# A change to a kernel

A Trainium2 kernel in raw Bass. Each change is traced through the code before it is run; then its result is given, and at the end why.

## The inputs

From the reference program:

~~~python
kernel_name = 'mk_prb_d1_jaxref_r4_e54384'
_drawn_inputs = setup_inputs
def setup_inputs(seed: int=0):
    np.random.seed(seed)
    _w = jnp.asarray
    def _L0_attn_setup():
        import jax, jax.numpy as jnp
        import numpy as np
        NUM_HEADS = 16
        ROPE_BASE = 10000.0
        def _rotate_half(x):
            xr = x.reshape(*x.shape[:-1], -1, 2)
            x1, x2 = (xr[..., 0], xr[..., 1])
            return jnp.stack((-x2, x1), axis=-1).reshape(x.shape)
        def _rope(x):
            hd = x.shape[-1]
            n = x.shape[-2]
            inv_freq = 1.0 / ROPE_BASE ** (jnp.arange(0, hd, 2, dtype=jnp.float32) / hd)
            freqs = jnp.outer(jnp.arange(n, dtype=jnp.float32), inv_freq)
            freqs = jnp.repeat(freqs, 2, axis=-1)
            return x * jnp.cos(freqs) + _rotate_half(x) * jnp.sin(freqs)
        key = jax.random.key(seed)
        k0, k1, k2 = jax.random.split(key, 3)
        B, N, D = (2, 512, 256)
        X = jax.random.normal(k0, (B, N, D), jnp.float32)
        Wqkv = jax.random.normal(k1, (D, 3 * D), jnp.float32) * D ** (-0.5)
        Wout = jax.random.normal(k2, (D, D), jnp.float32) * D ** (-0.5)
        bout = jnp.zeros((D,), jnp.float32)
        return {'X': X, 'Wqkv': Wqkv, 'Wout': Wout, 'bout': bout}
    _L0_attn_in = _L0_attn_setup()
    def _L0_ffn_setup():
        import jax, jax.numpy as jnp
        import numpy as np
        NUM_TRUE = 8
        NUM_NULL = 2
        NUM_EXPERTS = NUM_TRUE + NUM_NULL
        TOP_K = 2
        key = jax.random.key(seed)
        k0, k1, k2 = jax.random.split(key, 3)
        B, S, D = (4, 512, 256)
        inputs = jax.random.normal(k0, (B, S, D), dtype=jnp.float32)
        gate_w = jax.random.normal(k1, (NUM_EXPERTS, D), dtype=jnp.float32) * 0.02
        gate_b = jnp.zeros((NUM_EXPERTS,), dtype=jnp.float32)
        expert_w = jax.random.normal(k2, (NUM_TRUE, D, D), dtype=jnp.float32) * 0.02
        expert_b = jnp.zeros((NUM_TRUE, D), dtype=jnp.float32)
        return {'inputs': inputs, 'gate_w': gate_w, 'gate_b': gate_b, 'expert_w': expert_w, 'expert_b': expert_b}
    _L0_ffn_in = _L0_ffn_setup()
    _d = {'L0_attn_X': _L0_attn_in['X'], 'L0_attn_Wqkv': _L0_attn_in['Wqkv'], 'L0_attn_Wout': _L0_attn_in['Wout'], 'L0_attn_bout': _L0_attn_in['bout'], 'L0_ffn_gate_w': _L0_ffn_in['gate_w'], 'L0_ffn_gate_b': _L0_ffn_in['gate_b'], 'L0_ffn_expert_w': _L0_ffn_in['expert_w'], 'L0_ffn_expert_b': _L0_ffn_in['expert_b']}
    _x0 = _d['L0_attn_X']
    _d['L0_attn_X'] = jax.random.normal(jax.random.fold_in(jax.random.key(seed), 1), (2, 2048, 256), dtype=_x0.dtype)
    del _x0
    return _d
def setup_inputs(seed=0):
    import zlib
    import numpy as np
    out = dict(_drawn_inputs(seed))
    spreads = {'L0_attn_bout': (0.0, 0.1), 'L0_ffn_gate_b': (0.0, 0.1), 'L0_ffn_expert_b': (0.0, 0.1)}
    factors = {}
    for name, (base, spread) in spreads.items():
        noise = np.random.default_rng([zlib.crc32(name.encode()), seed]).standard_normal(out[name].shape)
        drawn = base * np.exp(spread * noise) if base else spread * noise
        out[name] = jnp.asarray(drawn.astype(out[name].dtype))
    for name, factor in factors.items():
        out[name] = (out[name] * factor).astype(out[name].dtype)
    return out
~~~

## The kernel

This version passes the check below. Parts that the changes do not touch are left out, as marked.

~~~python
from contextlib import ExitStack
import numpy as np
import concourse.bass as bass
from concourse import mybir
ALU = mybir.AluOpType
ACT = mybir.ActivationFunctionType
AX = mybir.AxisListType
F32 = mybir.dt.float32
BF16 = mybir.dt.bfloat16
U32 = mybir.dt.uint32
P = 128
B, N, D = 2, 2048, 256
HEADS, HD = 16, 16
EXPERTS, GATES = 8, 10
EPS = 1e-5
SCALE = HD ** -0.5
KC = D // P
TT = N // P
TILES = B * TT
CH = 512
CT = CH // P
CHUNKS = N // CH
QKT = 2 * D // P
HG = 4
# ... lines 25 to 27 left out
BLOCKS = ((3, 0), (2, 1), (1, 2))
PR = sum(n for n, _ in BLOCKS) * HD
MR = 3
LOW = -3.0e38
ONE = 1
def project(nc, x, wqk, wvg, we, be, bout, gb, cos, sin, qk_s, v_s, acc):
    with ExitStack() as ctx:
        sb = lambda n, s, d=F32: ctx.enter_context(nc.sbuf_tensor(n, s, d))
        sems = []
        def sem(n):
            sems.append(ctx.enter_context(nc.semaphore(n)))
            return sems[-1]
        pair = lambda n: [sem(f"{n}{i}") for i in range(2)]
# ... lines 41 to 76 left out
        psT = ctx.enter_context(nc.psum_tensor("psT", [P, 2, CH], F32))
        psQ = ctx.enter_context(nc.psum_tensor("psQ", [P, 2, CH], F32))
        psM = ctx.enter_context(nc.psum_tensor("psM", [P, 2, CH], F32))
        psC = ctx.enter_context(nc.psum_tensor("psC", [P, CH], F32))
# ... lines 81 to 86 left out
        const = sem("const")
# ... lines 88 to 115 left out
        carrier = sem("carrier")
# ... lines 117 to 122 left out
        def _(sp):
# ... lines 124 to 174 left out
        def _(pool):
# ... lines 176 to 212 left out
        def _(act):
# ... lines 214 to 248 left out
        def _(dve):
# ... lines 250 to 257 left out
            def norm_b(base):
                for t in range(CT):
                    dve.wait_ge(dve_step, ONE + base + t + 1)
                    dve.sem_inc(carrier, 1)
                    ins = nc.vector.bn_aggr(mv[:, t, :], stat[:, t, :])
                ins.then_inc(stats, 1)
            def norm_c(s, b, base, before=None):
# ... lines 265 to 269 left out
                for t in range(CT):
                    ins = nc.vector.tensor_scalar(xn[b][:, t, :], xs[b][:, t, :], mv[:, t, 0:1], rstd[:, t:t + 1],
# ... lines 272 to 291 left out
            def gates_b(s, b, base):
# ... lines 293 to 324 left out
                dve.wait_ge(dve_step, ONE + base + 20)
# ... lines 326 to 328 left out
            def combine(s, b, t, base):
                dve.wait_ge(gate_c, ONE + s + 1)
                for n4 in range(EXPERTS // 2):
                    slot, uses = n4 % 2, (EXPERTS // 4) * (CT * s + t)
                    dve.wait_ge(moe_ps, ONE + (EXPERTS // 2) * (CT * s + t) + n4 + 1)
                    e = 2 * n4
                    if n4 > 0:
                        dve.wait_ge(dve_step, ONE + base + n4)
# ... lines 337 to 339 left out
                    if n4 == 0:
                        ins = nc.vector.tensor_scalar(odd[t % 2][:, :], psM[:, slot, D:2 * D],
                                                      c9[b][:, t, e + 1:e + 2], None, ALU.mult)
                    else:
                        dve.wait_ge(moe_read[1 - slot], ONE + uses + (n4 - 1) // 2 + 1)
                        ins = nc.vector.scalar_tensor_tensor(out=odd[t % 2][:, :], in0=psM[:, slot, D:2 * D],
                                                             scalar=c9[b][:, t, e + 1:e + 2], in1=odd[t % 2][:, :],
                                                             op0=ALU.mult, op1=ALU.add)
                    ins.then_inc(moe_read[slot], 1)
                dve.wait_ge(bias_ps, ONE + CT * s + t + 1)
                dve.wait_ge(moe_read[1], ONE + uses + EXPERTS // 4)
                nc.vector.tensor_tensor(odd[t % 2][:, :], psB[:, :], odd[t % 2][:, :], ALU.add
                                        ).then_inc(bias_read, 1)
                dve.wait_ge(dve_step, ONE + base + EXPERTS // 2)
                dve.wait_ge(bias_read, ONE + CT * s + t + 1)
                nc.vector.tensor_tensor(xs[b][:, t, :], xs[b][:, t, :], odd[t % 2][:, :], ALU.add).then_inc(acc_ok, 1)
            GA, GB, CB, NA, NCC = 2, 20, EXPERTS // 2, CT, 1
            FIRST = NA + NCC
            EACH = GA + GB + CT * CB + NA + NCC
            dve.wait_ge(const, ONE + 7)
# ... lines 360 to 363 left out
            def body(j, last):
                dve.wait_ge(trig_in, ONE + 32 * j + 32)
                for b in range(NB):
                    s = 2 * j + b
                    at = FIRST + EACH * s
                    more = not (last and b == 1)
# ... lines 370 to 377 left out
                    at = at + GA + GB
                    if more:
                        norm_a(j + b, 1 - b)
                        norm_b(at)
                        at = at + NA
                    combine(s, b, 0, at)
                    at = at + CB
                    if more:
                        norm_c(s + 1, 1 - b, at, before=s)
                        at = at + NCC
                    for t in range(1, CT):
                        combine(s, b, t, at)
                        at = at + CB
            with dve.Fori(0, CHUNKS - 1) as j:
                body(j, False)
            body(CHUNKS - 1, True)
        @block.tensor
        def _(pe):
            def transposes(s, b):
                pe.wait_ge(xn_ok, ONE + s + 1)
                for k in range(KC):
                    for t in range(CT):
                        ins = pe.transpose(psT[:, k, t * P:(t + 1) * P], xn[b][:, t, k * P:(k + 1) * P], ident[:, :])
                    ins.then_inc(xT_ps, 1)
            pe.wait_ge(const, ONE + 7)
            transposes(0, 0)
            pe.wait_ge(w_in, ONE + 48)
            def body(j, last):
                for b in range(NB):
                    s = 2 * j + b
                    pe.wait_ge(xT_ok, ONE + KC * s + KC)
                    for t in range(CT):
                        if t >= 2:
                            pe.wait_ge(vg_ok, ONE + CT * s + t - 1)
                        for k in range(KC):
                            ins = pe.matmul(psT[:, t % 2, 0:D + GATES], xnT[b][:, k, t * P:(t + 1) * P],
                                            wvg_sb[:, k, :], start=(k == 0), stop=(k == KC - 1))
                        ins.then_inc(vg_ps, 1)
                    for q in range(QKT):
                        pe.wait_ge(rope_ok[(q - 2) % QKT], ONE + s + q // 2)
                        for k in range(KC):
                            ins = pe.matmul(psQ[:, q % 2, :], wqk_sb[:, k, q * P:(q + 1) * P], xnT[b][:, k, :],
                                            start=(k == 0), stop=(k == KC - 1))
                        ins.then_inc(qk_ps, 1)
                    if b == 0:
                        pe.wait_ge(w2_in, ONE + 16 * (EXPERTS + 2))
                    for t in range(CT):
                        for n4 in range(EXPERTS // 2):
                            pe.wait_ge(moe_read[n4 % 2], ONE + (EXPERTS // 4) * (CT * s + t) + n4 // 2)
                            for k in range(KC):
                                ins = pe.matmul(psM[:, n4 % 2, :], xnT[b][:, k, t * P:(t + 1) * P],
                                                we_sb[:, k, n4 * 2 * D:(n4 + 1) * 2 * D],
                                                start=(k == 0), stop=(k == KC - 1))
                            ins.then_inc(moe_ps, 1)
                            if t == 0 and n4 == 1:
                                pe.wait_ge(gate_c, ONE + s + 1)
                                pe.wait_ge(cT_ok, ONE + s)
                                for u in range(CT):
                                    ins = pe.transpose(psC[0:EXPERTS + 1, u * P:(u + 1) * P], c9[b][:, u, :],
                                                       ident[:, :])
                                ins.then_inc(cT_ps, 1)
                        if t == 0:
                            pe.wait_ge(cT_ok, ONE + s + 1)
                        pe.wait_ge(bias_read, ONE + CT * s + t)
                        pe.matmul(psB[:, :], c9T[:, t * P:(t + 1) * P], be_sb[:, :], start=True, stop=True
                                  ).then_inc(bias_ps, 1)
                        if t == 1 and not (last and b == 1):
                            transposes(s + 1, 1 - b)
            with pe.Fori(0, CHUNKS - 1) as j:
                body(j, False)
            body(CHUNKS - 1, True)
def attend(nc, qk_s, v_s, on):
    with ExitStack() as ctx:
        sb = lambda n, s, d=F32: ctx.enter_context(nc.sbuf_tensor(n, s, d))
        sems = []
        def sem(n):
            sems.append(ctx.enter_context(nc.semaphore(n)))
            return sems[-1]
        pair = lambda n: [sem(f"{n}{i}") for i in range(2)]
        quarters = lambda n: [[sem(f"{n}{i}{c}") for c in range(CHUNKS)] for i in range(2)]
        Qs = [sb(f"Qs{i}", [PR + MR, CHUNKS, HG, CH], BF16) for i in range(2)]
# ... lines 459 to 466 stand in the diff
        nmp = sb("nmp", [P, P // MQ, MQ], BF16)
# ... lines 468 to 474 stand in the diff
        psP = ctx.enter_context(nc.psum_tensor("psP", [P, 2, 2 * CH], F32))
        psO = ctx.enter_context(nc.psum_tensor("psO", [P, CH], F32))
# ... lines 477 to 492 stand in the diff
        units = [(c, kt) for c in reversed(range(CHUNKS)) for kt in range(CT * c + CT)]
        NU = len(units)
        diag = [kt - CT * c if kt >= CT * c else None for c, kt in units]
        q0s = [0 if d is None else d * P for d in diag]
        ends = [u for u, (c, kt) in enumerate(units) if kt == CT * c + CT - 1]
        PER_BANK = [len(range(i, NU * HG, SB)) for i in range(SB)]
# ... lines 499 to 538 stand in the diff
                row = 0
                for n, p in BLOCKS:
                    rows = slice(row, row + n * HD)
                    row += n * HD
                    sp.dma_start(Qs[r][rows, c, :, :].rearrange("r h n -> r (h n)"),
                                 qk_s[0, g, 0:n, :, c, :, :].rearrange("p d h n -> (p d) (h n)")
                                 ).then_inc(kv_in[r][c], 16)
                    src = qk_s[1, g, p, :, c, :, :].rearrange("d h n -> d (h n)")
                    sp.dma_start(Ks[r][rows, c, :, :].rearrange("r h n -> r (h n)"),
# ... lines 548 to 574 stand in the diff
        @block.gpsimd
# ... lines 576 to 587 stand in the diff
                                        pattern=[[-1, P]], channel_multiplier=1).then_inc(const, 1)
            def body(j):
                for r in range(2):
                    g = 2 * j + r
                    for u, (c, kt) in enumerate(units):
                        if diag[u] is not None:
                            for h in range(HG):
                                n = u * HG + h
                                pool.wait_ge(s_read[n % SB], ONE + PER_BANK[n % SB] * g + n // SB + 1)
                            v = probs[u % 2][:, :, q0s[u]:q0s[u] + P]
                            pool.sem_inc(carrier, 1)
                            nc.gpsimd.affine_select(out=v, in_=v, compare_op=ALU.is_ge, fill=0.0, base=0,
                                                    pattern=[[0, HG], [1, P]], channel_multiplier=-1
                                                    ).then_inc(masked, 1)
            with pool.Fori(0, GROUPS // 2) as j:
# ... lines 603 to 616 stand in the diff
                        for h in range(HG):
                            n = u * HG + h
                            act.wait_ge(s_ps, ONE + NU * HG * g + n + 1)
                            nc.scalar.activation(probs[u % 2][:, h, q0:CH], psS[:, n % SB, q0:CH], ACT.Exp,
                                                 scale=SCALE).then_inc(s_read[n % SB], 1)
                        if u - 1 in ends:
                            copy_out(ends.index(u - 1))
                    copy_out(CHUNKS - 1)
            with act.Fori(0, GROUPS // 2) as j:
                body(j)
# ... lines 627 to 637 stand in the diff
                nc.vector.tensor_copy(nmp[:, 0, :], nm[:, :]).then_inc(m_step, 1)
                dve.wait_ge(m_step, ONE + at + 2)
                nc.vector.tensor_tensor(nm[:, :], nm[:, :], nmp[:, 0, :], ALU.subtract).then_inc(m_step, 1)
                dve.wait_ge(m_step, ONE + at + 3)
# ... lines 642 to 732 stand in the diff
                    more = not (last and r == 1)
                    def scores(u, h):
                        n, q0 = u * HG + h, q0s[u]
                        c, kt = units[u]
                        if h == 0 and kt == 0:
                            pe.wait_ge(m_in[r][c], ONE + 16 * (j + 1))
                        pe.wait_ge(s_read[n % SB], ONE + PER_BANK[n % SB] * g + n // SB)
                        pe.matmul(psS[:, n % SB, q0:CH], Ks[r][:, kt // CT, h, kt % CT * P:(kt % CT + 1) * P],
                                  Qs[r][:, c, h, q0:CH], start=True, stop=True).then_inc(s_ps, 1)
                    def pv(u):
                        c, kt = units[u]
                        q0, end = q0s[u], u in ends
                        if diag[u] is None:
                            for h in range(HG):
                                n = u * HG + h
                                pe.wait_ge(s_read[n % SB], ONE + PER_BANK[n % SB] * g + n // SB + 1)
# ... lines 749 to 788 stand in the diff
def output(nc, wout, acc, on, out):
    with ExitStack() as ctx:
        sem = lambda n: ctx.enter_context(nc.semaphore(n))
        wo = ctx.enter_context(nc.sbuf_tensor("wo", [P, KC, D], F32))
        ident = ctx.enter_context(nc.sbuf_tensor("ident_c", [P, P], F32))
        aT = [ctx.enter_context(nc.sbuf_tensor(f"aT{i}", [P, KC, P], F32)) for i in range(2)]
        psT = ctx.enter_context(nc.psum_tensor("psT_c", [P, 4, CH], F32))
        ps = ctx.enter_context(nc.psum_tensor("ps", [P, 4, CH], F32))
        w_in = sem("wo_in")
        eye = sem("eye")
        t_ps = sem("t_ps")
        t_ok = sem("t_ok")
        o_ps = sem("o_ps")
        o_add = sem("o_add")
        o_out = sem("o_out")
        block = ctx.enter_context(nc.Block())
        @block.sync
        def _(sp):
            sp.dma_start(wo[:, :, :], wout.rearrange("(k p) n -> p k n", p=P)).then_inc(w_in, 16)
            for c in range(TILES // CT):
                sp.wait_ge(o_add, CT * (c + 1))
                sp.dma_start(out[c // CHUNKS, c % CHUNKS * CH:(c % CHUNKS + 1) * CH, :]
                             .rearrange("(t p) d -> p t d", p=P), acc[:, c * CT:(c + 1) * CT, :]).then_inc(o_out, 16)
            sp.wait_ge(o_out, 16 * TILES // CT)
        @block.gpsimd
        def _(pool):
            nc.gpsimd.memset(ident[:, :], 0.0).then_inc(eye, 1)
            pool.wait_ge(eye, 1)
            nc.gpsimd.affine_select(out=ident[:, :], in_=ident[:, :], compare_op=ALU.not_equal, fill=1.0, base=0,
                                    pattern=[[-1, P]], channel_multiplier=1).then_inc(eye, 1)
        @block.tensor
        def _(pe):
            def turn(t):
                if t >= 4:
                    pe.wait_ge(t_ok, t - 3)
                for k in range(KC):
                    ins = pe.transpose(psT[:, t % 4, k * P:(k + 1) * P], on[:, t // TT * KC + k, t % TT, :], ident[:, :])
                ins.then_inc(t_ps, 1)
            pe.wait_ge(eye, 2)
            pe.wait_ge(w_in, 16)
            turn(0)
            for t in range(TILES):
                if t + 1 < TILES:
                    turn(t + 1)
# ... lines 833 to 835 left out
                for k in range(KC):
                    ins = pe.matmul(ps[:, t % 4, 0:D], aT[t % 2][:, k, :], wo[:, k, :],
                                    start=(k == 0), stop=(k == KC - 1))
                ins.then_inc(o_ps, 1)
        @block.scalar
        def _(act):
            for t in range(TILES):
# ... lines 843 to 845 left out
                nc.scalar.copy(aT[t % 2][:, :, :].rearrange("p k n -> p (k n)"), psT[:, t % 4, 0:D]).then_inc(t_ok, 1)
        @block.vector
        def _(dve):
            for t in range(TILES):
                dve.wait_ge(o_ps, t + 1)
                nc.vector.tensor_tensor(acc[:, t, :], ps[:, t % 4, 0:D], acc[:, t, :], ALU.add).then_inc(o_add, 1)
def build(nc, x, wqk, wvg, wout, bout, gb, we, be, cos, sin, out):
    qk_s = nc.dram_tensor("qk_scratch", [2, GROUPS, 3, HD, CHUNKS, HG, CH], BF16, kind="Internal").ap()
    v_s = nc.dram_tensor("v_scratch", [GROUPS, P, TT, HG * VW], F32, kind="Internal").ap()
    with nc.sbuf_tensor("acc", [P, TILES, D], F32) as acc:
        project(nc, x, wqk, wvg, we, be, bout, gb, cos, sin, qk_s, v_s, acc)
        with nc.sbuf_tensor("on", [P, B * KC, TT, P], F32) as on:
            attend(nc, qk_s, v_s, on)
            output(nc, wout, acc, on, out)
def rotary_tables():
    inv = (1.0 / np.float32(10000.0) ** (np.arange(0, HD, 2, dtype=np.float32) / np.float32(HD))).astype(np.float32)
    f = np.arange(N, dtype=np.float32)[None, :] * np.tile(np.repeat(inv, 2), P // HD)[:, None]
    sign = np.where(np.arange(P) % 2 == 0, -1.0, 1.0).astype(np.float32)[:, None]
    return np.cos(f).astype(np.float32), (np.sin(f) * sign).astype(np.float32)
def kernel(L0_attn_X, L0_attn_Wqkv, L0_attn_Wout, L0_attn_bout, L0_ffn_gate_w, L0_ffn_gate_b, L0_ffn_expert_w,
# ... lines 866 to 868 left out
    wqkv = np.asarray(L0_attn_Wqkv)
# ... lines 870 to 889 left out
~~~

## The check

Each version is built for the chip and then run in the instruction-level simulator with its race detector on. The run must end, and the outputs must be finite and agree with the reference within bounds. A version can fail by a data race, a semaphore race, a deadlock, NaN or inf, wrong values, a read of memory that it has not written, or a refusal by the build. The simulator fills memory that was never written with NaN and refuses most reads of bytes that still belong to an earlier tile.

## Change 1, to the kernel above

~~~diff
--- before.py
+++ after.py
@@ -459,8 +459,8 @@
         Ks = [sb(f"Ks{i}", [PR + MR, CHUNKS, HG, CH], BF16) for i in range(2)]
         Vs = [sb(f"Vs{i}", [P, TT, HG * VW]) for i in range(2)]
         probs = [sb(f"probs{i}", [P, HG, CH]) for i in range(2)]
-        causal = sb("causal", [P, 2 * CH], BF16)
-        trash = sb("trash", [P, 2, 2 * CH], BF16)
+        causal = sb("causal", [P, P], BF16)
+        ones = sb("ones", [P, CH], BF16)
         MQ = HG * CT
         blk = sb("blk", [P, CHUNKS * MQ, 2])
         nm = sb("nm", [P, MQ])
@@ -468,7 +468,7 @@
         nmT = [sb(f"nmT{i}", [MR * MQ, P], BF16) for i in range(2)]
         identb = sb("identb", [P, P], BF16)
         identf = sb("identf", [P, P])
-        ot = [sb(f"ot{i}", [P, CH]) for i in range(2)]
+        ot = sb("ot", [P, CH])
         rs = sb("rs", [P, CT, HG])
         SB = 3
         psS = ctx.enter_context(nc.psum_tensor("psS", [P, SB, CH], F32))
@@ -477,16 +477,16 @@
         kv_in = quarters("kv_in")
         m_in = quarters("m_in")
         const = sem("const_b")
+        blank = sem("blank")
+        one_rows = sem("one_rows")
         s_ps = sem("s_ps")
         s_read = [sem(f"s_read{i}") for i in range(SB)]
         masked = sem("masked")
         pv_ok = pair("pv_ok")
         o_copied = sem("o_copied")
-        oT_ps = pair("oT_ps")
         r_ok = sem("r_ok")
-        o_norm = sem("o_norm")
-        first_ps = pair("first_ps")
-        first_ok = pair("first_ok")
+        item_ps = pair("item_ps")
+        item_ok = pair("item_ok")
         m_step = sem("m_step")
         carrier = sem("carrier_b")
         pool_b = sem("pool_b")
@@ -499,40 +499,141 @@
         PER_SLOT = NU // 2
         DG = sum(d is not None for d in diag)
         LOADS = 2 * len(BLOCKS) + 1
-        items = []
-        pending = None
-        LATER = 4
-        for c in reversed(range(CHUNKS)):
-            chunk = []
-            for h in range(HG):
-                for qt in range(c * CT, c * CT + CT):
-                    keys = (qt + 1) * P
-                    if qt >= 2 * CT:
-                        chunk.append((h, qt, 0, 2 * CH, False))
-                        chunk.append((h, qt, 2 * CH, keys - 2 * CH, True))
+        W = 2 * CH
+        def of_chunk(ahead, c):
+            head, full = [], []
+            for qt in range(c * CT, c * CT + CT):
+                k0 = W if qt * P >= W else 0
+                keys = (qt + 1) * P - k0
+                nh = 4 if keys <= W // 4 else 2 if keys <= W // 2 else 1
+                head += [("q", ahead, qt, h, nh, k0, keys, True) for h in range(0, HG, nh)]
+                if k0:
+                    full += [("q", ahead, qt, h, 1, 0, W, False) for h in range(HG)]
+            return head + full
+        LATER = 3
+        def with_m(chunks, carried):
+            seq = []
+            for ahead, c in chunks:
+                its = of_chunk(ahead, c)
+                if carried is not None:
+                    its.insert(LATER, ("m",) + carried)
+                seq += its
+                carried = (ahead, c)
+            return seq
+        first_items = with_m([(1, 3), (1, 0)], None)
+        NF = len(first_items)
+        def schedule(more):
+            queue = with_m([(0, 2), (0, 1)] + ([(1, 3), (1, 0)] if more else []), (0, 0))
+            if not more:
+                queue.append(("m", 0, 1))
+            LAT = 120
+            inf = float("inf")
+            order = []
+            t, act, dve, pool = 0.0, 0.0, 0.0, 0.0
+            slot_free = [0.0, 0.0]
+            parts_at = {(0, 0): 0.0}
+            m_at = {3: 0.0, 0: 0.0}
+            s_end, read_end, pv_end, mask_end, copied = {}, {}, {}, {}, {}
+            acts = []
+            for u in range(NU):
+                acts += [("e", u, h) for h in range(HG)]
+                if u - 1 in ends:
+                    acts.append(("c", u - 1))
+            acts.append(("c", NU - 1))
+            ns = nv = n_item = 0
+            outs = []
+            last_q = {}
+            for it in queue:
+                if it[0] == "q":
+                    last_q[it[1], it[2] // CT] = it
+            while ns < NU * HG or nv < NU or queue or outs or acts:
+                while acts:
+                    kind, u = acts[0][:2]
+                    if kind == "e":
+                        h = acts[0][2]
+                        if (u, h) not in s_end or (u >= 2 and u - 2 not in pv_end):
+                            break
+                        act = max(act, s_end[u, h] + LAT, pv_end.get(u - 2, 0.0) + LAT) + (CH - q0s[u]) * 0.833 + 60
+                        read_end[u, h] = act
+                        if h == HG - 1:
+                            if diag[u] is not None:
+                                pool = max(pool, act + LAT) + 700
+                                mask_end[u] = pool
+                            else:
+                                mask_end[u] = act
                     else:
-                        chunk.append((h, qt, 0, keys, True))
-            if pending is not None:
-                chunk.insert(LATER, ("m", pending))
-            pending = c
-            items += chunk
-        items.append(("m", 0))
-        last_of = {}
-        for n, it in enumerate(items):
-            if it[0] != "m":
-                last_of[it[1] // CT] = n
-        NI = len(items)
-        assert NI % 2 == 0
-        START = 3
-        cost = np.cumsum([200 if i[0] == "m" else i[3] + 70 for i in items])
-        ucost = np.cumsum([0] * START + [CH - q for q in q0s[START:]])
-        plan = [[] for _ in range(NU)]
-        for n, c in enumerate(cost):
-            plan[int(np.searchsorted(ucost, (c - 1) / cost[-1] * ucost[-1]))].append(n)
-        plan[NU - 1].remove(NI - 1)
+                        if u not in pv_end:
+                            break
+                        act = max(act, pv_end[u] + LAT) + 490
+                        copied[u] = act
+                        outs.append(u)
+                    acts.pop(0)
+                n = n_item
+                slot = n % 2
+                item, item_at = None, inf
+                if outs and (copied[outs[0]] + LAT <= max(t, slot_free[slot]) or not queue):
+                    item, item_at = ("o", 0, units[outs[0]][0]), max(slot_free[slot], copied[outs[0]] + LAT)
+                elif queue:
+                    item = queue[0]
+                    item_at = slot_free[slot]
+                    if item[0] == "m":
+                        item_at = max(item_at, parts_at[item[1:]] + LAT)
+                s_at = pv_at = inf
+                if ns < NU * HG:
+                    u, h = divmod(ns, HG)
+                    s_at = 0.0
+                    if ns >= SB:
+                        s_at = read_end.get(divmod(ns - SB, HG), inf) + LAT
+                    if units[u][1] == 0:
+                        s_at = max(s_at, m_at.get(units[u][0], inf))
+                if nv < NU:
+                    pv_at = mask_end.get(nv, inf) + LAT
+                    if units[nv][1] == 0 and nv:
+                        pv_at = max(pv_at, copied.get(nv - 1, inf) + LAT)
+                at = min(item_at, s_at, pv_at)
+                t = max(t, at)
+                if item_at <= t:
+                    if item[0] == "q":
+                        cols = item[4] * item[6]
+                        cost, work = cols * 0.417 + (60 * item[4] if item[7] else 0) + 20, cols * 1.042 + 70
+                    elif item[0] == "m":
+                        cost, work = 60, 200
+                    else:
+                        cost, work = 480, 900
+                    t += cost
+                    dve = max(dve, t + LAT) + work
+                    slot_free[slot] = dve + LAT
+                    if item[0] == "m":
+                        m_at[item[2] if item[1] == 0 else -1] = dve + 2800
+                    if item[0] == "q" and last_q[item[1], item[2] // CT] is item:
+                        dve += 1000
+                        parts_at[item[1], item[2] // CT] = dve
+                    outs.pop(0) if item[0] == "o" else queue.pop(0)
+                    order.append(item)
+                    n_item += 1
+                elif pv_at <= t:
+                    t += (CH - q0s[nv]) * 1.75 + 30
+                    pv_end[nv] = t
+                    order.append(("pv", nv))
+                    nv += 1
+                else:
+                    t += (CH - q0s[ns // HG]) * 0.417 + 5
+                    s_end[divmod(ns, HG)] = t
+                    order.append(("s",) + divmod(ns, HG))
+                    ns += 1
+            return order
+        orders = {more: schedule(more) for more in (True, False)}
+        is_item = lambda x: x[0] in "qmo"
+        lists = {more: [x for x in orders[more] if is_item(x)] for more in orders}
+        NI = len(lists[True])
+        assert NI % 2 == 0, (NI, NF, orders[True])
+        M_PARTS = {(0, 2): 2, (0, 1): 3, (1, 3): 4, (1, 0): 5}
+        M_TURN = {(0, 0): 1, (0, 2): 2, (0, 1): 3, (1, 3): 4}
+        def slot_of(n):
+            return (NF + n) % 2
+        def uses(g, n):
+            return NI // 2 * g + (NF + n) // 2
         block = ctx.enter_context(nc.Block())
-        def q_rows(r, h, qt):
-            return Qs[r][0:PR, qt // CT, h, qt % CT * P:(qt % CT + 1) * P]
         @block.sync
         def _(sp):
             def load(g, r, c):
@@ -548,27 +649,30 @@
                                  src.unsqueeze(0).to_broadcast([n, HD, HG * CH])).then_inc(kv_in[r][c], 16)
                 sp.dma_start(Vs[r][:, c * CT:(c + 1) * CT, :],
                              v_s[g, :, c * CT:(c + 1) * CT, :]).then_inc(kv_in[r][c], 16)
-            def store_m(g, r, c):
-                n = items.index(("m", c))
-                sp.wait_ge(first_ok[n % 2], ONE + NI // 2 * g + n // 2 + 1)
+            def store_m(slot, count, turn, r, c):
+                sp.wait_ge(item_ok[slot], ONE + count + 1)
                 sp.dma_start(Qs[r][PR:PR + MR, c, :, :].rearrange("r h n -> r (h n)"),
-                             nmT[c % 2][:, :]).then_inc(m_in[r][c], 16)
-            for r in range(2):
-                for c in reversed(range(CHUNKS)):
-                    load(r, r, c)
+                             nmT[turn % 2][:, :]).then_inc(m_in[r][c], 16)
             for c in reversed(range(CHUNKS)):
-                store_m(0, 0, c)
+                load(0, 0, c)
+            n = first_items.index(("m", 1, 3))
+            store_m(n % 2, n // 2, 0, 0, 3)
+            for c in reversed(range(CHUNKS)):
+                load(1, 1, c)
             def body(j, last):
                 for r in range(2):
                     g = 2 * j + r
-                    for n, c in enumerate(reversed(range(CHUNKS))):
-                        if not last:
-                            u = ends[n]
+                    more = not (last and r == 1)
+                    n = 0
+                    for x in orders[more]:
+                        if x[0] == "m":
+                            store_m(slot_of(n), uses(g, n), M_TURN[x[1:]], r ^ x[1], x[2])
+                        elif x[0] == "pv" and x[1] in ends and not last:
+                            u = x[1]
                             sp.wait_ge(pv_ok[u % 2], ONE + PER_SLOT * g + u // 2 + 1)
                             sp.sem_inc(carrier, 1)
-                            load(g + 2, r, c)
-                        if not (last and r == 1):
-                            store_m(g + 1, 1 - r, c)
+                            load(g + 2, r, units[u][0])
+                        n += is_item(x)
             with sp.Fori(0, GROUPS // 2 - 1) as j:
                 body(j, False)
             body(GROUPS // 2 - 1, True)
@@ -576,12 +680,11 @@
         def _(pool):
             for every in sems:
                 pool.sem_inc(every, ONE)
+            nc.gpsimd.memset(causal[:, :], 0.0).then_inc(pool_b, 1)
             nc.gpsimd.memset(identb[:, :], 0.0).then_inc(pool_b, 1)
             nc.gpsimd.memset(identf[:, :], 0.0).then_inc(pool_b, 1)
-            nc.gpsimd.memset(causal[:, :], 0.0).then_inc(pool_b, 1)
             pool.wait_ge(pool_b, ONE + 3)
-            tri = causal[:, 2 * CH - P:2 * CH]
-            nc.gpsimd.affine_select(out=tri, in_=tri, compare_op=ALU.is_ge, fill=LOW, base=0,
+            nc.gpsimd.affine_select(out=causal[:, :], in_=causal[:, :], compare_op=ALU.is_ge, fill=LOW, base=0,
                                     pattern=[[-1, P]], channel_multiplier=1).then_inc(const, 1)
             for eye in (identb, identf):
                 nc.gpsimd.affine_select(out=eye[:, :], in_=eye[:, :], compare_op=ALU.not_equal, fill=1.0, base=0,
@@ -603,14 +706,19 @@
                 body(j)
         @block.scalar
         def _(act):
+            act.wait_ge(blank, ONE + 1)
+            for r in range(2):
+                nc.scalar.copy(Ks[r][PR:PR + MR, :, :, :].rearrange("r c h n -> r (c h) n"),
+                               ones[PR:PR + MR, :].unsqueeze(1).to_broadcast([MR, CHUNKS * HG, CH])
+                               ).then_inc(one_rows, 1)
             def body(j):
                 for r in range(2):
                     g = 2 * j + r
                     def copy_out(n):
-                        u, i, use = ends[n], n % 2, 2 * g + n // 2
+                        u = ends[n]
                         act.wait_ge(pv_ok[u % 2], ONE + PER_SLOT * g + u // 2 + 1)
-                        act.wait_ge(oT_ps[i], ONE + use)
-                        nc.scalar.copy(ot[i][:, :], psO[:, :]).then_inc(o_copied, 1)
+                        act.wait_ge(r_ok, ONE + CHUNKS * g + n)
+                        nc.scalar.copy(ot[:, :], psO[:, :]).then_inc(o_copied, 1)
                     for u, (c, kt) in enumerate(units):
                         q0 = q0s[u]
                         act.wait_ge(pv_ok[u % 2], ONE + PER_SLOT * g + u // 2)
@@ -627,11 +735,10 @@
         @block.vector
         def _(dve):
             MS = 5
-            def parts(g, c):
-                at = MS * (CHUNKS * g + CHUNKS - 1 - c)
-                n = last_of[c]
-                for k in (n - 1, n):
-                    dve.wait_ge(first_ok[k % 2], ONE + NI // 2 * g + k // 2 + 1)
+            def parts(turn, c, waits):
+                at = MS * turn
+                for slot, count in waits:
+                    dve.wait_ge(item_ok[slot], ONE + count + 1)
                 nc.vector.tensor_reduce(nm[:, :], blk[:, c * MQ:(c + 1) * MQ, :], AX.X, ALU.max, negate=True
                                         ).then_inc(m_step, 1)
                 dve.wait_ge(m_step, ONE + at + 1)
@@ -642,91 +749,108 @@
                 nc.vector.tensor_copy(nmp[:, 1, :], nm[:, :]).then_inc(m_step, 1)
                 dve.wait_ge(m_step, ONE + at + 4)
                 nc.vector.tensor_tensor(nmp[:, 2, :], nm[:, :], nmp[:, 1, :], ALU.subtract).then_inc(m_step, 1)
-            def first(g, n, before):
-                slot = n % 2
-                dve.wait_ge(first_ps[slot], ONE + NI // 2 * g + n // 2 + 1)
-                if items[n][0] == "m":
-                    c = items[n][1]
-                    sm, count = before(c)
-                    if sm is not None:
-                        dve.wait_ge(sm, ONE + 16 * count)
-                    nc.vector.tensor_copy(nmT[c % 2][:, :], psP[0:MR * MQ, slot, :].bitcast(BF16)[:, 0:P]
-                                          ).then_inc(first_ok[slot], 1)
-                    return
-                h, qt, k0, keys, last = items[n]
-                m = blk[:, qt // CT * MQ + h * CT + qt % CT, int(last):int(last) + 1]
-                if last:
-                    dve.sem_inc(carrier, 1)
-                    ins = nc.vector.tensor_tensor_reduce(trash[:, slot, 0:keys], psP[:, slot, 0:keys],
-                                                         causal[:, 2 * CH - keys:2 * CH], 1.0, LOW,
-                                                         ALU.add, ALU.max, m)
-                else:
-                    ins = nc.vector.tensor_reduce(m, psP[:, slot, 0:keys], AX.X, ALU.max)
-                ins.then_inc(first_ok[slot], 1)
-                if n == last_of[qt // CT]:
-                    parts(g, qt // CT)
-            def normalise(j, r, n):
-                g = 2 * j + r
-                c, at = CHUNKS - 1 - n, CHUNKS * g + n
-                t = psO[:, :].rearrange("p (t h w) -> p t h w", t=CT, h=HG)
-                dve.wait_ge(oT_ps[n % 2], ONE + 2 * g + n // 2 + 1)
+            def reduce(item, slot):
+                _, _, qt, h, nh, k0, keys, last = item
+                row = qt // CT * MQ + h * CT + qt % CT
+                nc.vector.tensor_reduce(blk[:, row:row + (nh - 1) * CT + 1:CT, int(last)],
+                                        psP[:, slot, :].rearrange("p (h n) -> p h n", h=nh)[:, :, 0:keys],
+                                        AX.X, ALU.max).then_inc(item_ok[slot], 1)
+            def turned(slot, turn):
+                nc.vector.tensor_copy(nmT[turn % 2][:, :], psP[0:MR * MQ, slot, :].bitcast(BF16)[:, 0:P]
+                                      ).then_inc(item_ok[slot], 1)
+            def normalise(j, r, n, c, slot):
+                at = CHUNKS * (2 * j + r) + n
+                t = psP[:, slot, 0:CH].rearrange("p (t h w) -> p t h w", t=CT, h=HG)
                 nc.vector.reciprocal(rs[:, :, :], t[:, :, :, HD]).then_inc(r_ok, 1)
                 dve.wait_ge(r_ok, ONE + at + 1)
                 dst = on[:, bass.ds(j, 1), c * CT:(c + 1) * CT, r * GR:(r + 1) * GR].rearrange("p o t (h w) -> p (o t) h w", h=HG)
                 nc.vector.tensor_tensor(dst, t[:, :, :, 0:HD],
                                         rs[:, :, :].unsqueeze(3).to_broadcast([P, CT, HG, HD]), ALU.mult
-                                        ).then_inc(o_norm, 1)
-            nc.vector.memset(blk[:, :, :], LOW).then_inc(const, 1)
-            nc.vector.memset(nmp[:, :, :], 0.0).then_inc(const, 1)
-            for r in range(2):
-                nc.vector.memset(Ks[r][PR:PR + MR, :, :, :], 1.0).then_inc(const, 1)
-            dve.wait_ge(const, ONE + 7)
-            for n in range(NI):
-                first(0, n, lambda c: (m_in[0][c + 2], 1) if c < 2 else (None, 0))
+                                        ).then_inc(item_ok[slot], 1)
+            nc.vector.memset(ones[:, :], 1.0).then_inc(blank, 1)
+            nc.vector.memset(blk[:, :, :], LOW).then_inc(blank, 1)
+            nc.vector.memset(nmp[:, :, :], 0.0).then_inc(blank, 1)
+            dve.wait_ge(blank, ONE + 3)
+            done = {}
+            for n, item in enumerate(first_items):
+                dve.wait_ge(item_ps[n % 2], ONE + n // 2 + 1)
+                if item[0] == "m":
+                    turned(n % 2, 0)
+                    continue
+                reduce(item, n % 2)
+                c = item[2] // CT
+                if not any(x[0] == "q" and x[2] // CT == c for x in first_items[n + 1:]):
+                    done[c] = n
+                    parts((3, 0).index(c), c, [(k % 2, k // 2) for k in (n - 1, n)])
             def body(j, last):
                 for r in range(2):
                     g = 2 * j + r
-                    def before(c):
-                        return (m_in[1 - r][c + 2], j + r + 1) if c < 2 else (m_in[r][c - 2], j + 1)
                     more = not (last and r == 1)
-                    for u in range(NU):
-                        todo = list(plan[u]) if more else []
-                        if todo:
-                            first(g + 1, todo.pop(0), before)
-                        if u - 2 in ends:
-                            normalise(j, r, ends.index(u - 2))
-                        for n in todo:
-                            first(g + 1, n, before)
-                    if more:
-                        first(g + 1, NI - 1, before)
-                    normalise(j, r, CHUNKS - 1)
+                    items = lists[more]
+                    for n, item in enumerate(items):
+                        slot = slot_of(n)
+                        dve.wait_ge(item_ps[slot], ONE + uses(g, n) + 1)
+                        if item[0] == "q":
+                            reduce(item, slot)
+                            key = (item[1], item[2] // CT)
+                            if not any(x[0] == "q" and (x[1], x[2] // CT) == key for x in items[n + 1:]):
+                                parts(4 * g + M_PARTS[key], key[1], [(slot_of(k), uses(g, k)) for k in (n - 1, n)])
+                        elif item[0] == "m":
+                            ahead, c = item[1:]
+                            if c == 0:
+                                dve.wait_ge(m_in[1 - r][1], ONE + 16 * (j + r))
+                            elif c == 2:
+                                dve.wait_ge(m_in[r][3], ONE + 16 * (j + 1))
+                            elif c == 1:
+                                dve.wait_ge(m_in[r][0], ONE + 16 * (j + 1))
+                            else:
+                                dve.wait_ge(m_in[r][2], ONE + 16 * (j + 1))
+                            turned(slot, M_TURN[item[1:]])
+                        else:
+                            normalise(j, r, CHUNKS - 1 - item[2], item[2], slot)
             with dve.Fori(0, GROUPS // 2 - 1) as j:
                 body(j, False)
             body(GROUPS // 2 - 1, True)
         @block.tensor
         def _(pe):
-            def first(g, r, n):
-                slot = n % 2
-                if items[n][0] == "m":
-                    pe.wait_ge(m_step, ONE + 5 * (CHUNKS * g + CHUNKS - items[n][1]))
-                    pe.wait_ge(first_ok[slot], ONE + NI // 2 * g + n // 2)
-                    pe.transpose(psP[:, slot, :].bitcast(BF16)[:, 0:P], nmp[:, :, :].rearrange("p m n -> p (m n)"),
-                                 identb[:, :]).then_inc(first_ps[slot], 1)
-                    return
-                h, qt, k0, keys, last = items[n]
-                pe.wait_ge(first_ok[slot], ONE + NI // 2 * g + n // 2)
-                for k in range(0, keys, CH):
-                    w = min(CH, keys - k)
-                    ins = pe.matmul(psP[:, slot, k:k + w], q_rows(r, h, qt), Ks[r][0:PR, (k0 + k) // CH, h, 0:w],
-                                    start=True, stop=True)
-                ins.then_inc(first_ps[slot], 1)
-            def arrived(j, r):
-                for c in range(CHUNKS):
-                    pe.wait_ge(kv_in[r][c], ONE + 16 * LOADS * (j + 1))
-            pe.wait_ge(const, ONE + 7)
-            arrived(0, 0)
-            for n in range(NI):
-                first(0, 0, n)
+            def scores_q(item, slot, r):
+                _, _, qt, h0, nh, k0, keys, last = item
+                for i in range(nh):
+                    h, at = h0 + i, i * (W // nh)
+                    q = Qs[r][0:PR, qt // CT, h, qt % CT * P:(qt % CT + 1) * P]
+                    cuts = [k for k in (0, CH) if k < keys - (P if last else 0)]
+                    for k in cuts:
+                        w = min(CH, keys - (P if last else 0) - k)
+                        c, off = divmod(k0 + k, CH)
+                        ins = pe.matmul(psP[:, slot, at + k:at + k + w], q, Ks[r][0:PR, c, h, off:off + w],
+                                        start=True, stop=True)
+                    if last:
+                        k = keys - P
+                        c, off = divmod(k0 + k, CH)
+                        pe.matmul(psP[:, slot, at + k:at + k + P], q, Ks[r][0:PR, c, h, off:off + P],
+                                  start=True, stop=False)
+                        ins = pe.matmul(psP[:, slot, at + k:at + k + P], identb[:, :], causal[:, :],
+                                        start=False, stop=True)
+                ins.then_inc(item_ps[slot], 1)
+            def turn_m(slot, turn):
+                pe.wait_ge(m_step, ONE + 5 * (turn + 1))
+                pe.sem_inc(carrier, 1)
+                pe.transpose(psP[:, slot, :].bitcast(BF16)[:, 0:P], nmp[:, :, :].rearrange("p m n -> p (m n)"),
+                             identb[:, :]).then_inc(item_ps[slot], 1)
+            def arrived(count, r, chunks):
+                for c in chunks:
+                    pe.wait_ge(kv_in[r][c], ONE + 16 * LOADS * count)
+            pe.wait_ge(const, ONE + 3)
+            arrived(1, 0, (3, 2))
+            for n, item in enumerate(first_items):
+                pe.wait_ge(item_ok[n % 2], ONE + n // 2)
+                if item[0] == "m":
+                    turn_m(n % 2, 0)
+                    continue
+                if n == [x[0] == "q" and x[5] == 0 for x in first_items].index(True):
+                    arrived(1, 0, (1, 0))
+                scores_q(item, n % 2, 0)
+            pe.wait_ge(one_rows, ONE + 2)
             def body(j, last):
                 for r in range(2):
                     g = 2 * j + r
@@ -749,40 +873,36 @@
                         else:
                             pe.wait_ge(masked, ONE + DG * g + sum(d is not None for d in diag[:u]) + 1)
                         if kt == 0:
-                            pe.wait_ge(o_norm, ONE + CHUNKS * g + (CHUNKS - 1 - c))
+                            pe.wait_ge(o_copied, ONE + CHUNKS * g + (CHUNKS - 1 - c))
                         for h in range(HG):
                             ins = pe.matmul(psO[h * VW:(h + 1) * VW, q0:CH], Vs[r][:, kt, h * VW:(h + 1) * VW],
                                             probs[u % 2][:, h, q0:CH], start=(kt == 0), stop=end,
                                             tile_position=(0, h * VW))
                         ins.then_inc(pv_ok[u % 2], 1)
-                    def turn(n):
-                        pe.wait_ge(o_copied, ONE + CHUNKS * g + n + 1)
-                        for t in range(CT):
-                            ins = pe.transpose(psO[:, t * P:(t + 1) * P], ot[n % 2][:, t * P:(t + 1) * P],
-                                               identf[:, :])
-                        ins.then_inc(oT_ps[n % 2], 1)
-                    for u in range(NU):
-                        todo = list(plan[u]) if more else []
-                        if u == START and more:
-                            arrived(j + r, 1 - r)
-                        scores(u, 0)
-                        scores(u, 1)
-                        if todo:
-                            first(g + 1, 1 - r, todo.pop(0))
-                        if u - 2 in ends:
-                            turn(ends.index(u - 2))
-                        scores(u, 2)
-                        if todo:
-                            first(g + 1, 1 - r, todo.pop(0))
-                        scores(u, 3)
-                        if u > 0:
-                            pv(u - 1)
-                        while todo:
-                            first(g + 1, 1 - r, todo.pop(0))
-                    if more:
-                        first(g + 1, 1 - r, NI - 1)
-                    pv(NU - 1)
-                    turn(CHUNKS - 1)
+                    n, here = 0, False
+                    for x in orders[more]:
+                        if x[0] == "s":
+                            scores(x[1], x[2])
+                            continue
+                        if x[0] == "pv":
+                            pv(x[1])
+                            continue
+                        slot = slot_of(n)
+                        if x[0] == "q" and x[1] == 1 and not here:
+                            arrived(j + r + 1, 1 - r, range(CHUNKS))
+                            here = True
+                        pe.wait_ge(item_ok[slot], ONE + uses(g, n))
+                        if x[0] == "q":
+                            scores_q(x, slot, r ^ x[1])
+                        elif x[0] == "m":
+                            turn_m(slot, 4 * g + M_TURN[x[1:]])
+                        else:
+                            pe.wait_ge(o_copied, ONE + CHUNKS * g + (CHUNKS - 1 - x[2]) + 1)
+                            for t in range(CT):
+                                ins = pe.transpose(psP[:, slot, t * P:(t + 1) * P], ot[:, t * P:(t + 1) * P],
+                                                   identf[:, :])
+                            ins.then_inc(item_ps[slot], 1)
+                        n += 1
             with pe.Fori(0, GROUPS // 2 - 1) as j:
                 body(j, False)
             body(GROUPS // 2 - 1, True)
~~~

### Trace

1. Inventory, in diff order.
 - Buffers: `causal` shrinks to [P, P], `trash` goes, `ones` [P, CH] BF16 appears, and `ot` becomes single.
 - Semaphores: `blank`, `one_rows`, `item_ps` and `item_ok` are new. `oT_ps`, `o_norm`, `first_ps` and `first_ok` go.
 - Scheduling: `schedule` simulates an order of scores ("s"), "pv", maxima ("q"), turns ("m") and output transposes ("o").
 - SP: loads and `store_m` follow that order.
 - Pool: `causal` is now a plain triangle.
 - ACT: it copies `ones` into rows 96..98 of `Ks`, and `copy_out` waits on `r_ok`.
 - DVE: `reduce`, `turned` and `normalise` work on `psP` slots.
 - PE: the mask is added by an identity matmul, and output transposes go to `psP`.

2. Item counts. Chunk 3 gives 16 heads and 16 full items. Chunk 0 gives 1+1+2+2 = 6, chunk 2 gives 6+16 = 22, and chunk 1 gives 16. `first_items` is 32+6+1, so NF = 39. A group with `more` has 22+16+32+6 = 76 "q", 4 "m" and 4 "o", so NI = 84 and the assert holds. Slot 1 is used 19 times in the first items. Body n=0 has slot (39+0)%2 = 1 and use 39//2 = 19, so it continues exactly. At g=1, n=0 the use is 42+19 = 61, and the global index 123 gives 123//2 = 61.

3. `scores_q`. For qt=0, nh=4 and keys=128: `cuts` is empty, and the masked block sits at at+0 with at = 0, 256, 512, 768, so no bank is crossed. For keys=640, cuts = [0] with w=512, then the block is at 512. For keys=1024, cuts are 0 (512 wide) and 512 (384 wide), then 896. The pair `start=True, stop=False` and `start=False, stop=True` is adjacent on PE, so no other start clears that bank's bits between them. The PSUM page of the Trainium skill says a start clears bits and not data, so earlier finished columns survive. LOW in BF16 is finite, and zero times it is zero, so no NaN arises.

4. `reduce`. For nh=2, rows `row` and `row+4` are written, which is h and h+1 in `h * CT + qt % CT`. The input is [P, nh, keys], all of it written by PE. Column 0 of `blk` for chunks 0 and 1 stays LOW from the memset. Both slots' latest counts are waited on in `parts`, which covers every earlier reduce.

5. Could `nmp` be overwritten before its transpose? Each "m" stands three "q" items into the next chunk, except the one that the last group appends after all its "q" items, and every chunk has at least six. DVE passes `item_ps` of that "m" before the next `parts`. The turns run 0, 1 | 2, 3, 4, 5 and then 4g+2 onward, and `m_step` waits of 5*(turn+1) match. The question is answered by `dve.wait_ge(item_ps[slot], ...)`.

6. `nmT[turn % 2]` reuse. Turn 4g+1 follows turn 4g-1, chunk 1 of the other r, waited as `m_in[1 - r][1]` with 16*(j+r): zero at g=0, 16 at g=1. Turn 4g+2 follows 4g, which is `m_in[r][3]`. Turn 4g+3 follows 4g+1, which is `m_in[r][0]`. Turn 4g+4 follows 4g+2, which is `m_in[r][2]`. All name the right store.

7. Loads. Chunk 2 of `Qs[r]` and `Ks[r]` is now read by (0, 2) items during group g. The reload for g+2 waits for the last pv of chunk 2. That chunk's scores wait on `m_in[r][2]`, whose turn follows those items. Key chunk 2 is not needed by lower query chunks. The first items need chunks 3 and 2 only, and item 16, the first with k0=0, triggers `arrived(1, 0, (1, 0))`.

8. `ot` and `psO`. `copy_out(n)` waits `r_ok` at ONE+CHUNKS*g+n, so the previous reciprocal has run, and that followed the transposes reading `ot`. The next pv with kt=0 waits `o_copied`. Can ACT and PE lock? An "o" for n-1 would have to be ordered after scores that need ACT beyond `copy_out(n)`, or after the next chunk's first pv, which waits for `copy_out(n)`. The nearest ends are 4 units apart and ready "o" items precede queue items, so no cycle shows. PSUM totals 3+4+1 = 8 banks. SBUF use shrinks.

9. Start-up waits. Pool executes `for every in sems: pool.sem_inc(every, ONE)`, and all waits are offset by ONE. PE waits `const` at ONE+3 = 4: one from that loop plus three selects, the full total, and the selects come after the loop in Pool's program. PE is therefore gated on the loop, as is everything driven by its items: `item_ok`, `m_step`, `s_ps`, `m_in`. DVE waits `blank` at ONE+3 = 4, also a full total: Pool's one and three memsets. `one_rows` at ONE+2 = 3 is full too.

10. ACT's new first wait is `act.wait_ge(blank, ONE + 1)`, threshold 2. The increments on `blank` are Pool's ONE and three from DVE: `ones`, `blk`, `nmp`. DVE waits for nothing before its memsets, so Pool's increment and DVE's are unordered. One schedule reaches 2 by Pool plus `ones`. Another reaches it by `ones` plus `blk`, before Pool gets to `blank`, which sits behind sixteen `kv_in`/`m_in` semaphores and `const`. Different increments can meet the same wait.

11. Does that hurt the data? DVE is a strict FIFO and `ones` is its first memset, so `ones` is counted in either set and the copied bytes are right. The values survive, but the semaphore is still one on which two unordered engines race below the total. Removing DVE's wait on `const` leaves nothing ordering its memsets after Pool's loop. No printed line inside the block closes this. The Trainium skill does not say whether entry to the block synchronises, and an entry barrier would precede Pool's loop anyway.

12. Remaining new accesses. ACT's copy starts at partition 96 on both sides and its rows are disjoint from the loads' 0..95. PE reads them after `one_rows`. `normalise` has one PSUM input and one SBUF input, which is legal.

13. Weighing. Arithmetic, slots, turn reuse and bank use all hold. The one uncovered place is ACT's partial wait on `blank`, shared by Pool and DVE. It is met at the very start and is a property of the program's order, not of timing. Since it is harmless to values, a pass remains possible if the detector tolerates it. The forecast is a semaphore race there.

Verdict before the run: it fails with a semaphore race (chance of passing: 42 in 100).

### Result

The version failed with a semaphore race.

~~~text
SemaphoreRace: Activation (I-3384) waits for semaphore $178 blank >= 2, which can be met by DVE (I-4895) (incremented it to 1), DVE (I-4896) (incremented it to 2) and also by DVE (I-4895) (incremented it to 1), Pool (I-2963) (incremented it to 4): on hardware the wait may pass after either.
~~~

## Trying a fix

Step 10 found it: Activation's threshold 2 on `blank` ($178) is met by DVE's I-4895 and I-4896, or by I-4895 and Pool's I-2963. The repair must count all four increments; raising `act.wait_ge(blank, ONE + 1)` does so without another semaphore.

~~~diff
--- before.py
+++ after.py
@@ -707,5 +707,5 @@
         @block.scalar
         def _(act):
-            act.wait_ge(blank, ONE + 1)
+            act.wait_ge(blank, ONE + 3)
             for r in range(2):
                 nc.scalar.copy(Ks[r][PR:PR + MR, :, :, :].rearrange("r c h n -> r (c h) n"),
~~~

Threshold 4 is the full total on `blank`, one from Pool and three from DVE, so no subset meets it, and DVE's memsets wait for nothing, so no cycle arises. ACT's two increments on `one_rows` may still meet Pool's in either order, but PE waits for all three. No buffer changes. The risk is a fault in the simulated order, the turns or left-out lines that this race hid; the printed counts agree, so a pass is likelier. Chance of passing: 82 in 100.

The patched version failed with a data race.

~~~text
RaceCondition: Single-core race (core 0)
WRITE(rs) without proper synchronization with prior op READ(rs) which is DVE instruction #846, but this WRITE is only synchronized with DVE instructions through #845.
Prior Instruction I-5385 : DVE TensorTensor out=[dt.float32@on_set:R[DVE_tmp_5390][[8192, 128], [128, 4], [1, 64]]] in=[dt.float32@psP_set+1024:[[2048, 128], [32, 16], [1, 16]], dt.float32@rs_set:[[16, 128], [1, 16], [0, 16]]] op=AluOpType.mult  update:S[item_ok1]++1
Current Instruction I-5395 : DVE Reciprocal wait:S[item_ps0]>=R[DVE_tmp_5392] out=[dt.float32@rs_set:[[16, 128], [1, 16]]] in=[dt.float32@psP_set+16:[[2048, 128], [32, 16]]]  update:S[r_ok]++1
~~~

### A second try, on top of the first

The first fault is gone; a second one that it hid now shows. DVE's Reciprocal I-5395 writes `rs` while the previous `normalise`'s TensorTensor I-5385, instruction #846, may still read it; DVE is synchronized only through #845. I-5385 raises `item_ok1` and I-5395 waits `item_ps0`, so the two are "o" items in opposite slots. PE's wait before filling a slot covers item n-2, and `item_ps[slot]` does not tell DVE that item n-1 is complete. With an item between them the chain suffices; in adjacent "o" items it does not. The change set this off by letting `schedule` place them side by side. The Reciprocal needs item n-1 complete: `item_ok[1 - slot]` at `uses(g, n - 1) + 1`. `parts` already waits for n-1, so the "o" branch is the only place.

~~~diff
--- before.py
+++ after.py
@@ -808,4 +808,5 @@
                             turned(slot, M_TURN[item[1:]])
                         else:
+                            dve.wait_ge(item_ok[1 - slot], ONE + uses(g, n - 1) + 1)
                             normalise(j, r, CHUNKS - 1 - item[2], item[2], slot)
             with dve.Fori(0, GROUPS // 2 - 1) as j:
~~~

Every item raises `item_ok` of its slot once, so the threshold is exactly the count after item n-1, all from DVE itself and ahead of the wait; it is reachable and no cycle arises. For n = 0 the formula gives use 19 of slot 0, the last first item. Item n-2 and older are covered through PE. `nm`, `nmp`, `nmT` and `ot` have their own chains. The remaining risk is a further race in left-out lines or a wrong value. Chance of passing: 82 in 100.

The patched version passed the check.

The check passes: `ONE + 3` closes the `blank` race, and the added wait orders adjacent "o" items; the values agree. The patched version was not run on a chip. ACT's copy loses its start right after `ones`. "must count all four" is false: a wait on increments from DVE alone would also do. "all from DVE itself" is false: the threshold includes Pool's `ONE`.

## Why change 1 failed

A wait for at least a count races when an increment that it did not count can stand in for one that it counted, being ordered neither after the wait nor after the increments that it counted. The first message applies this rule to `blank`. The passing kernel's memsets signalled `const`, and its waits asked for `ONE + 7`, the full total of Pool's 1, three selects and four memsets.

The second run adds a rule: the check takes a write on VectorE as unordered after a read by an earlier VectorE instruction until a wait or an explicit drain shows that the read has finished. Before the change PE waited for `o_norm`, raised by the multiplication that reads `rs`, before the next chunk's first `pv`. The next `oT_ps` came after that, so DVE's next reciprocal was ordered. The change put `o_copied` in that place, and the only DVE signal that ACT's copy behind it waits for is `r_ok`, raised by the reciprocal and not by the multiplication. With adjacent "o" items nothing else orders the two.

On a chip the copied bytes of `ones` would likely be right (not run). Pool alone gives 1, so a DVE increment is always needed. The PSUM page of the Trainium skill calls VectorE's queue strict FIFO and says engine-attached updates fire on completion, so the first one is that of `ones`, the only buffer ACT reads.

The trace in hindsight. The forecast was right, and step 10 decided it. Step 11 rightly found that the `ones` increment is in both sets; its remark on block entry was a guess, and the checker found no order between Pool's loop and the memsets. One sentence of step 11 gives a wrong cause: "Removing DVE's wait on `const` leaves nothing ordering its memsets after Pool's loop." In the passing kernel `dve.wait_ge(const, ONE + 7)` stood after the memsets, so it never ordered them after Pool's loop.

Step 13's "The one uncovered place" is false. The trace followed `ot` and `psO` in step 8 but not the reuse of the single `rs`, and the second run showed a race there. The patched version closes both. The recounts agree: NF 39, NI 84, `uses` 61 at g=1, eight PSUM banks, and a total of 4 on both `const` and `blank`.

To carry over. When a new semaphore joins a list that another engine bumps at start, compare each wait on it with the full total; a wait below the total is a semaphore race, even where the data would be right, when an increment that it did not count can stand in for one that it counted, being ordered neither after the wait nor after the increments that it counted. When a change drops a semaphore, look for each buffer whose reuse it ordered, even on one engine.
